# A change to a kernel

A Trainium2 kernel in raw Bass. Each change is traced through the code before it is run; then its result is given, and at the end why.

## The kernel

This version passes the check below. Parts that the changes do not touch are left out, as marked.

~~~python
from contextlib import ExitStack
from itertools import zip_longest
import concourse.bass as bass
from concourse import mybir
from concourse.alu_op_type import AluOpType as ALU
F32 = mybir.dt.float32
BF16 = mybir.dt.bfloat16
I32 = mybir.dt.int32
ACT = mybir.ActivationFunctionType
AX_X = mybir.AxisListType.X
P = 128
DM = 256
T = 256
TC = T // P
FC = DM // P
# ... lines 16 to 21 left out
N_EXP = 64
TOP = 6
CAP = 96
FF = 128
SHARED = 512
BIG = 1e30
LAMBDA_INIT = 0.8 - 0.6
def past(b, n):
    return True if not isinstance(b, int) else b >= n
def opens(a):
    return isinstance(a.n, int) and a.n == 0
def held(eng, count):
    if isinstance(count, int):
        return count
    register = eng.alloc_register()
    eng.reg_mov(register, count)
    return register
# ... lines 39 to 41 left out
        base = (at - lag) % 3
        self.slot = (base + shift) % 3
        self.turn = (self.n - base) // 3 if isinstance(t, int) else None
        self.on = not isinstance(t, int) or 0 <= self.n < n_batches
# ... lines 46 to 48 left out
def run_stage(eng, step, n_batches, lags, shift, begin):
    first = next(f for f in range(lags + 3, lags + 6) if (n_batches - f) % 3 == 0)
    for t in range(begin, first):
        whole(step(lambda lag, t=t: At(t, t, lag, n_batches, shift)))
    with eng.Fori(0, (n_batches - first) // 3) as i:
        for r in range(3):
            def at_lag(lag, r=r):
                a = At(i * 3 + (first + r), first + r, lag, n_batches, shift)
                a.turn = i + (first + r - lag - (first + r - lag) % 3) // 3
                return a
            whole(step(at_lag))
def run_both(eng, self_step, cross_step, n_batches, self_lags, cross_lags):
    shift = n_batches % 3
    run_stage(eng, self_step, n_batches, self_lags, 0, 0)
    for t in range(self_lags):
        ending = self_step(lambda lag, t=n_batches + t: At(t, t, lag, n_batches, 0))
        opening = cross_step(lambda lag, t=t: At(t, t, lag, n_batches, shift))
        for _ in zip_longest(ending, opening):
            pass
# ... lines 68 to 74 stand in the diff
    RM = RK + NP
    SCALE = HD ** -0.5
# ... lines 77 to 79 left out
    N_TOK = n_batches * T
    STACK_LOADS = []
    for is_q in (True, False):
        part_of = [pair[0 if is_q else 1] for pair in PAIRS]
        at = 0
# ... lines 85 to 99 left out
    KEYS = ctxT_in.shape[1]
    E = 2
    D = HD // E
    NGR = 8
# ... lines 104 to 108 left out
    QW, KW = E * T, E * KEYS
# ... lines 110 to 116 stand in the diff
        at = 0
        while at < len(part_of):
            n_run = 1
            while at + n_run < len(part_of) and part_of[at + n_run] == part_of[at] + n_run:
# ... lines 121 to 130 left out
    with ExitStack() as ctx:
        def sb(label, shape, dt=F32):
            return ctx.enter_context(nc.sbuf_tensor(f"att_{label}", shape, dt))
        sems = []
        def sem(label):
            sems.append(nc.alloc_semaphore(f"att_{label}"))
            return sems[-1]
# ... lines 138 to 142 left out
        p_k = ctx.enter_context(nc.psum_tensor("self_p_k", [P, 512], F32))
# ... lines 144 to 150 left out
        o_bias = sb("o_bias", [P, TC, DM])
# ... lines 152 to 158 stand in the diff
        qkb = sb("qkb", [P, 2, 2, T])
# ... lines 160 to 191 left out
        e_bias = sb("cross_e_bias", [P, TC, N_EXP])
        lam_in = sb("cross_lam_in", [P, 4, 8])
        lam_pr = sb("cross_lam_pr", [P, 2, 8])
# ... lines 195 to 206 stand in the diff
        cqk = qk[:, :, :, :].rearrange("p z c n -> p (z c n)")[:, 0:QW + KW]
# ... lines 208 to 224 left out
        x2T = sb("cross_x2T", [P, 3, FC, T])
        gate_e = sb("cross_gate_e", [P, TC, N_EXP])
        gate_1 = sb("cross_gate_1", [P, TC, N_EXP])
        gate = sb("cross_gate", [P, TC, N_EXP])
        gate_b = sb("cross_gate_b", [P, TC, N_EXP + 2])
# ... lines 230 to 251 stand in the diff
        s_pj = sem("projection_in_psum")
# ... lines 253 to 285 left out
        s_y = sem("y_ready")
# ... lines 287 to 293 stand in the diff
        c_x = [sem(f"cross_x_loaded{p}") for p in range(3)]
# ... lines 295 to 318 left out
        c_exp = sem("cross_probs_ready")
# ... lines 320 to 337 left out
        c_lg = sem("cross_logits_in_psum")
# ... lines 339 to 356 stand in the diff
        block = ctx.enter_context(nc.Block())
        @block.sync
        def _(sp):
# ... lines 360 to 374 left out
            def cross_loads():
                loads = [(w_q[:, :, :, :].rearrange("p f c m -> p f (c m)"), CW["q"].rearrange("(f p) m -> p f m", p=P)),
                         (w_k[:, :, :, :].rearrange("p f c m -> p f (c m)"), CW["k"].rearrange("(f p) m -> p f m", p=P)),
                         (cb_proj[:, :], CW["proj_bias"]),
# ... lines 379 to 385 stand in the diff
                for dst, src in loads:
                    sp.dma_start(dst, src).then_inc(c_wts, 16)
                assert len(loads) == C_N_LOADS
            def step(at_lag):
                X, A, B, M, S, O, R = (at_lag(lag) for lag in range(7))
                if X.on:
                    if past(X.n, 3):
                        sp.wait_ge(s_vp, X.n - 2)
                    sp.dma_start(xT[:, X.slot, :, :], xT_rows[X.n]).then_inc(s_x[X.slot], 16)
# ... lines 395 to 400 left out
                if B.on:
# ... lines 402 to 408 left out
                    for is_q, row, src_row, m in STACK_LOADS:
                        stack, src = (q_stack, q_src) if is_q else (k_stack, k_src)
                        sp.dma_start(stack[row:row + m, B.slot, :], src[src_row:src_row + m, :])\
                          .then_inc(s_st[B.slot], 16)
                if R.on:
                    sp.wait_ge(s_yb, R.n + 1)
                    sp.dma_start(res_rows[R.n], y_res[:, R.slot, :, :]).then_inc(s_bst[R.slot], 16)
                    if opens(R):
# ... lines 417 to 424 stand in the diff
                        sp.dma_start(rows[O.n], zeros[:, :, :]).then_inc(s_zero, 16)
# ... lines 426 to 444 left out
            def cross_step(at_lag):
                X, A, B, M, S, R, Q = (at_lag(lag) for lag in (0, 1, 2, 3, 4, 6, 7))
# ... lines 447 to 467 left out
                if B.on:
# ... lines 469 to 475 left out
                    for e in range(E):
                        q_src = cq_dram[B.slot][e].rearrange("t (d h) n -> (t d) (h n)", h=NH)
                        k_src = ck_dram[B.slot][e].rearrange("t (d h) n -> (t d) (h n)", h=NH)
                        for is_q, row, src_row, m in C_STACK_LOADS:
                            stack, src, n = (q_stack, q_src, T) if is_q else (k_stack, k_src, KEYS)
# ... lines 481 to 485 left out
                if R.on:
                    sp.wait_ge(c_r2, R.n + 1)
                    sp.dma_start(yT_out[R.n], x2T[:, R.slot, :, :]).then_inc(c_tst[R.slot], 16)
# ... lines 489 to 493 left out
                                     cnmaxT[k * E * NH:(k + 1) * E * NH, M.slot, :]).then_inc(c_mr[M.slot], 16)
# ... lines 495 to 500 stand in the diff
                    sp.wait_ge(c_wts, 16)
                    sp.wait_ge(c_lo, n_lo)
                    if past(A.n, 3):
                        sp.wait_ge(c_st[A.slot], 16 * C_N_ST * A.turn)
# ... lines 505 to 510 left out
            sp.wait_ge(s_zero, 16 * len(moe) * (n_batches + 1))
# ... lines 512 to 514 left out
            for p in range(3):
# ... lines 516 to 521 stand in the diff
            def scores(S, g):
                if g or past(S.n, 1):
                    pe.wait_ge(s_exp, NG * S.n + g)
                if g == 0:
                    pe.wait_ge(s_mr[S.slot], 16 * NP * (S.turn + 1))
# ... lines 527 to 756 left out
            def cross_step(at_lag):
# ... lines 758 to 764 left out
                if opens(A):
                    pe.wait_ge(c_wts, 16 * C_N_LOADS)
                    pe.wait_ge(c_init, C_N_INIT)
# ... lines 768 to 774 stand in the diff
                        pe.wait_ge(c_v, 2 * (A.n - 1))
# ... lines 776 to 841 left out
                if B.on:
# ... lines 843 to 849 stand in the diff
                    mm.then_inc(c_vp, 1)
# ... lines 851 to 879 left out
                if M.on:
                    n_nmp = held(pe, M.n + 1)
                    pe.wait_ge(c_init, C_N_INIT)
                    pe.wait_ge(c_nmp, n_nmp)
# ... lines 884 to 890 stand in the diff
# ... lines 891 to 913 left out
                if R.on:
# ... lines 915 to 931 stand in the diff
            run_both(pe, step, cross_step, n_batches, LAGS, C_LAGS)
        @block.scalar
        def _(act):
            act.wait_ge(s_wp, 48)
            act.activation(identb[:, :], ident[:, :], ACT.Copy).then_inc(s_init, 1)
            def exp(S, g):
# ... lines 938 to 940 left out
                act.activation(probs[:, g % 4, :], p_sc[:, :, :].rearrange("p b n -> p (b n)"), ACT.Exp,
                               scale=SCALE).then_inc(s_exp, 1)
# ... lines 943 to 1053 left out
            def cross_step(at_lag):
# ... lines 1055 to 1069 left out
                if R.on:
                    act.wait_ge(c_sh, R.n + 1)
                    if past(R.n, 3):
                        act.wait_ge(c_stored[R.slot], 16 * R.turn)
# ... lines 1074 to 1077 left out
                    for c in range(TC):
                        ins = act.activation(y_sb[:, R.slot, c, :], y_sum[:, c, :], ACT.Identity,
                                             bias=shift[:, c:c + 1], scale=crstd[:, c:c + 1])
                    ins.then_inc(c_y, 1)
                if A.on and not shared(A):
                    copy_k(A)
# ... lines 1084 to 1091 stand in the diff
                if R.on:
                    act.wait_ge(c_r2p, R.n + 1)
                    if past(R.n, 3):
                        act.wait_ge(c_lg, R.n - 2)
                        act.wait_ge(c_tst[R.slot], 16 * R.turn)
                    act.activation(x2T[:, R.slot, :, :].rearrange("p f n -> p (f n)"), p_q[:, :], ACT.Copy).then_inc(c_r2, 1)
# ... lines 1098 to 1167 left out
        def _(dve):
# ... lines 1169 to 1290 left out
            def choose(R):
                c = 5 * R.n
                n_biased = held(dve, c + 3)
                dve.wait_ge(c_init, C_N_INIT)
                dve.wait_ge(c_gc, n_biased)
                for tc in range(TC):
                    ins = dve.max(top_v[:, tc, :], gate_b[:, tc, :])
                ins.then_inc(c_gc, 1)
                n_top = held(dve, c + 4)
                dve.wait_ge(c_init, C_N_INIT)
                dve.wait_ge(c_gc, n_top)
                for tc in range(TC):
                    ins = dve.match_replace(without[:, tc, :], top_v[:, tc, :], gate_b[:, tc, :], -BIG)
                ins.then_inc(c_gc, 1)
# ... lines 1305 to 1311 stand in the diff
                dve.wait_ge(c_mask, Q.n + 1)
                dve.tensor_tensor(gate_m[:, :, :], gate[:, :, :], mask[:, :, :], ALU.mult).then_inc(c_gm, 1)
                dve.wait_ge(c_gm, c + 1)
                dve.tensor_reduce(gate_s[:, :], gate_m[:, :, :], AX_X, ALU.add).then_inc(c_gm, 1)
                dve.wait_ge(c_gm, c + 2)
                dve.tensor_scalar(gate_s1[:, :], gate_s[:, :], 1e-20, None, ALU.add).then_inc(c_gm, 1)
# ... lines 1318 to 1320 left out
                if past(Q.n, 3):
                    dve.wait_ge(c_pst[Q.slot], 16 * Q.turn)
                for tc in range(TC):
# ... lines 1324 to 1364 stand in the diff
                if M.on:
# ... lines 1366 to 1374 left out
                if S.on:
# ... lines 1376 to 1392 stand in the diff
                    dve.wait_ge(c_red, NGR * (M.n + 1))
# ... lines 1394 to 1417 left out
                if O.on:
                    dve.wait_ge(c_out, O.n + 1)
                    dve.wait_ge(c_res_in[O.slot], 16 * (O.turn + 1))
# ... lines 1421 to 1424 left out
                    dve.tensor_tensor(y_sum[:, :, :].rearrange("p c n -> p (c n)"), p_q[:, :],
                                      x_res[:, O.slot, :, :].rearrange("p c n -> p (c n)"), ALU.add).then_inc(c_sum, 1)
                yield
                if B.on:
                    cross_reduce(B, 2)
# ... lines 1430 to 1436 stand in the diff
                    for c in range(TC):
                        dve.bn_stats(cstats[:, c, :], y_sum[:, c, :]).then_inc(c_ln, 1)
                    n_stats = held(dve, base + 2)
                    dve.wait_ge(c_init, C_N_INIT)
# ... lines 1441 to 1444 left out
                        dve.bn_aggr(cmv[:, c, :], cstats[:, c, :]).then_inc(c_ln, 1)
# ... lines 1446 to 1452 stand in the diff
            def step(at_lag):
                A, O, R = (at_lag(lag) for lag in (1, 5, 6))
                if opens(O):
                    pool.wait_ge(s_wts, 16 * N_LOADS)
                    pool.wait_ge(s_init, N_INIT)
                if R.on:
                    pool.wait_ge(s_y, R.n + 1)
                    if past(R.n, 3):
                        pool.wait_ge(s_bst[R.slot], 16 * R.turn)
# ... lines 1462 to 1491 left out
                if O.on:
# ... lines 1493 to 1497 left out
                    pool.tensor_scalar(var_eps[:, :], mv[:, :, 1], EPS, None, ALU.add).then_inc(s_ve, 1)
# ... lines 1499 to 1501 left out
                if A.on:
                    pool.wait_ge(s_mid, A.n + 1)
                    pool.tensor_tensor(parts[:, :, 2, :, :].rearrange("p z c n -> p z (c n)"),
# ... lines 1505 to 1569 stand in the diff
                    pool.wait_ge(c_ln, n_mv)
                    if past(O.n, 1):
                        pool.wait_ge(c_y, n_y)
                    pool.tensor_scalar(cvar_eps[:, :], cmv[:, :, 1], EPS, None, ALU.add).then_inc(c_ve, 1)
                    pool.tensor_scalar(neg_mean[:, :], cmv[:, :, 0], -1.0, None, ALU.mult).then_inc(c_ve, 1)
                    n_ve = held(pool, 2 * (O.n + 1))
                    pool.wait_ge(c_init, C_N_INIT)
                    pool.wait_ge(c_ve, n_ve)
# ... lines 1578 to 1599 stand in the diff
    ROW = DM + N_EXP
    SK = SHARED // P
    NF = n_batches // 2
# ... lines 1603 to 1617 stand in the diff
    finish_at = {u: f for f, u in enumerate(FINISH)}
    scale_at = {u + 2: f for f, u in enumerate(FINISH)}
    store_at = {u + 3: f for f, u in enumerate(FINISH)}
    x_rows = x2.rearrange("(b c p) d -> b p c d", p=P, c=TC)
# ... lines 1622 to 1625 left out
    with ExitStack() as ctx:
        def sb(label, shape, dt=F32):
            return ctx.enter_context(nc.sbuf_tensor(f"ffn_{label}", shape, dt))
        def sem(label):
            return outer.enter_context(nc.semaphore(f"ffn_{label}"))
        def bank(label):
            return ctx.enter_context(nc.psum_tensor(f"ffn_{label}", [P, 512], F32))
        ident = sb("ident", [P, P])
# ... lines 1634 to 1639 stand in the diff
        x_sb = sb("x_sb", [P, 3, TC, DM])
        xg = sb("xg", [CAP, NX, EJ, ROW])
# ... lines 1642 to 1656 left out
        shift = sb("shift", [P, 3, FT])
# ... lines 1658 to 1665 stand in the diff
        s_g = [sem(f"tokens_gathered{p}") for p in range(NX)]
# ... lines 1667 to 1690 left out
        def _(sp):
            for dst, src in ((ident[:, :], C["ident"]),
# ... lines 1693 to 1700 stand in the diff
                        sp.wait_ge(s_hp, 2 * (t - 2))
                    sp.dma_start(xT[:, t % 3, :, :], x2T[t]).then_inc(s_x[t % 3], 16)
# ... lines 1703 to 1727 left out
        def _(pe):
            pe.wait_ge(s_w, 48)
            for u in range(END):
# ... lines 1731 to 1772 left out
                if u in out_at:
# ... lines 1774 to 1777 left out
                    for j in range(EJ):
# ... lines 1779 to 1784 stand in the diff
                t, second = u // 2, u % 2
                if u in hidden_at:
                    k = hidden_at[u]
# ... lines 1788 to 1809 left out
        def _(dve):
            dve.memset(xg[:, :, :, :], 0.0).then_inc(s_z, 1)
            dve.memset(neg_half[:, :], -0.5).then_inc(s_z, 1)
            for u in range(END):
# ... lines 1814 to 1825 left out
                if not second and 1 <= t <= n_batches:
                    b = t - 1
                    dve.wait_ge(s_yp, b + 1)
                    dve.tensor_tensor(acc[:, b * TC * DM:(b + 1) * TC * DM], p_y[:, :],
                                      x_sb[:, b % 3, :, :].rearrange("p c n -> p (c n)"), ALU.add).then_inc(s_y, 1)
                if u in out_at:
# ... lines 1832 to 1834 left out
                    if k >= 3:
                        for j in range(EJ):
                            dve.wait_ge(s_add[j], 16 * (k - 2))
                    for j in range(EJ):
# ... lines 1839 to 1844 stand in the diff
                    dve.wait_ge(s_y, 2 * (f + 1))
                    if f >= 3:
                        dve.wait_ge(s_o, f - 2)
                    dve.tensor_tensor(r_sb[:, f % 3, :, :].rearrange("p c n -> p (c n)"),
                                      both[:, f % 2, :, :].rearrange("p c n -> p (c n)"),
                                      acc[:, f * FT * DM:(f + 1) * FT * DM], ALU.add).then_inc(s_sum, 1)
# ... lines 1851 to 1853 left out
                    for c in range(FT):
                        ins = dve.bn_stats(stats[:, c, :], r_sb[:, f % 3, c, :])
                    ins.then_inc(s_st, 1)
# ... lines 1857 to 1859 left out
                    for c in range(FT):
                        ins = dve.bn_aggr(mv[:, f % 3, c, :], stats[:, c, :])
                    ins.then_inc(s_mv, 1)
# ... lines 1863 to 1869 stand in the diff
                    out=xg[:, k % NX, j, :], out_offset=None, in_=x2[:, :],
                    in_offset=bass.IndirectOffsetOnAxis(ap=slots[:, e:e + 1], axis=0),
                    bounds_check=n_tok - 1, oob_is_err=False).then_inc(s_g[k % NX], 16)
            def add(k, j):
# ... lines 1874 to 1876 left out
                pool.indirect_dma_start(
                    out=moe[j][:, :], out_offset=bass.IndirectOffsetOnAxis(ap=slots[:, e:e + 1], axis=0),
                    in_=ye[:, k % 3, j, :], in_offset=None, bounds_check=n_tok + CAP - 1, oob_is_err=True,
                    compute_op=ALU.add).then_inc(s_add[j], 16)
            for u in range(END):
                if u in gather_at:
                    k = gather_at[u]
# ... lines 1884 to 1889 stand in the diff
                    k = add_at[u]
                    pool.wait_ge(s_ye, k + 1)
                    add(k, 0)
# ... lines 1893 to 1900 left out
                if u in finish_at:
# ... lines 1902 to 1908 left out
                    pool.tensor_scalar(neg_mean[:, :], mv[:, f % 3, :, 0], -1.0, None, ALU.mult).then_inc(s_ve, 1)
# ... lines 1910 to 1914 left out
def program(nc, A, out):
    x = A["x"]
    n_tok = x.shape[0]
    n_batches = n_tok // T
    W = {k: {n[len(k) + 1:]: a for n, a in A.items() if n.startswith(k + "_")} for k in ("self", "cross", "ffn", "const")}
    x1 = nc.dram_tensor("x1", [n_tok, DM], F32, kind="Internal").ap()
# ... lines 1921 to 1932 stand in the diff
    out = {"x": a["x"].reshape(-1, DM)}
    out["x_by_feature"] = a["x"].transpose(0, 2, 1).reshape(-1, T)
    out["ctx_by_feature"] = a["ctx_1024"].transpose(0, 2, 1).reshape(-1, a["ctx_1024"].shape[1])
# ... lines 1936 to 1955 left out
    freqs = np.power(f32(10000.0), np.arange(0, HD, 2, dtype=f32) / f32(HD)).astype(f32)
    angles = (np.arange(T, dtype=f32)[:, None] * freqs[None]).astype(f32).astype(np.float64)
    out["const_cos"] = np.repeat(np.cos(angles).astype(f32).T, NH, 0)
# ... lines 1959 to 1965 stand in the diff
# ... lines 1966 to 1969 left out
    A = {n[3:]: nc.dram_tensor(n, v.shape, mybir.dt.from_np(v.dtype), kind="ExternalInput").ap()
         for n, v in arrays.items()}
    n_tok = A["x"].shape[0]
# ... lines 1973 to 1976 left out
~~~

## The check

Each version is built for the chip and then run in the instruction-level simulator with its race detector on. The run must end, and the outputs must be finite and agree with the reference within bounds. A version can fail by a data race, a semaphore race, a deadlock, NaN or inf, wrong values, a read of memory that it has not written, or a refusal by the build. The simulator fills memory that was never written with NaN and refuses most reads of bytes that still belong to an earlier tile.

## Change 1, to the kernel above

~~~diff
--- before.py
+++ after.py
@@ -68,7 +68,7 @@
     run_stage(eng, cross_step, n_batches, cross_lags, shift, self_lags)
     for t in range(n_batches, n_batches + cross_lags):
         whole(cross_step(lambda lag, t=t: At(t, t, lag, n_batches, shift)))
-def attention(nc, n_batches, x_in, xT_in, W, ctxT_in, CW, consts, y_out, res_out, z_out, yT_out, table, moe):
+def attention(nc, n_batches, x_in, xT_in, W, ctxT_in, CW, consts, y_out, res_out, z_out, yT_out, counts_out, moe):
     LAGS = 6
     NR = 2
     RK = 6 * HD
@@ -110,7 +110,7 @@
     C_SCALE = D ** -0.5
     EARLY = 3
     C_N_LOADS = 12 + TC
-    C_N_INIT = 9
+    C_N_INIT = 5
     C_STACK_LOADS = []
     for is_q in (True, False):
         part_of = [pair[0 if is_q else 1] for pair in PAIRS]
@@ -152,7 +152,6 @@
         next_bias = sb("next_bias", [P, TC, DM])
         neg_half = sb("neg_half", [P, TC])
         zeros = sb("zeros", [P, TC, DM])
-        spare = sb("spare_rows", [CAP, N_EXP], I32)
         cos_t = sb("cos_t", [P, T])
         sin_t = sb("sin_t", [P, T])
         xT = sb("xT", [P, 3, FC, T])
@@ -195,12 +194,9 @@
         lam_e = sb("cross_lam_e", [P, 2])
         lam_n = sb("cross_lam_n", [P, 1])
         lam_1 = sb("cross_lam_1", [P, 1])
-        earlier_f = sb("cross_earlier_f", [P, P])
-        earlier = sb("cross_earlier", [P, P], BF16)
-        everyone = sb("cross_everyone", [P, P], BF16)
+        until_f = sb("cross_until_f", [P, P])
+        until = sb("cross_until", [P, P], BF16)
         ones = sb("cross_ones", [P, P], BF16)
-        e_number_f = sb("cross_e_number_f", [1, N_EXP])
-        e_number = sb("cross_e_number", [P, N_EXP], BF16)
         cx_sb = xT
         cxT = sb("cross_xT", [P, FC, T])
         ctxT = sb("cross_ctxT", [P, 3, FC, KEYS])
@@ -230,22 +226,16 @@
         top_v = sb("cross_top_v", [P, TC, 8])
         without = sb("cross_without", [P, TC, N_EXP + 2])
         mask = sb("cross_mask", [P, TC, N_EXP], BF16)
-        mask_sum = sb("cross_mask_sum", [P, N_EXP], BF16)
-        key = sb("cross_key", [P, TC, N_EXP])
-        key_8 = sb("cross_key_8", [P, TC, 8])
-        slot_i = sb("cross_slot_i", [P, 3, TC, TOP], I32)
+        counts = sb("cross_counts", [N_EXP, 3, T], BF16)
         gate_m = sb("cross_gate_m", [P, TC, N_EXP])
         gate_s = sb("cross_gate_s", [P, TC])
         gate_s1 = sb("cross_gate_s1", [P, TC])
         gate_r = sb("cross_gate_r", [P, TC])
         prob = sb("cross_prob", [P, 3, TC, N_EXP])
-        tok_f = sb("cross_tok_f", [P, TC])
-        tok_i = sb("cross_tok_i", [P, 3, TC], I32)
         s_wp = sem("projection_weights_loaded")
         s_cs = sem("angles_loaded")
         s_wts = sem("other_weights_loaded")
-        s_sp = sem("spare_rows_ready")
-        s_zero = sem("sums_and_table_cleared")
+        s_zero = sem("sums_cleared")
         s_init = sem("init_done")
         s_x = [sem(f"x_loaded{p}") for p in range(3)]
         s_res_in = [sem(f"residual_loaded{p}") for p in range(3)]
@@ -287,7 +277,6 @@
         s_yb = sem("y_biased")
         s_stored = [sem(f"y_stored{p}") for p in range(3)]
         s_bst = [sem(f"biased_y_stored{p}") for p in range(3)]
-        s_table = sem("table_cleared")
         c_wts = sem("cross_weights_loaded")
         c_init = sem("cross_init_done")
         c_lam = sem("cross_lambda_chain")
@@ -339,18 +328,13 @@
         c_ge = sem("cross_gate_exp_ready")
         c_gc = sem("cross_gate_chain")
         c_mask = sem("cross_mask_ready")
-        c_pos = sem("cross_positions_in_psum")
-        c_key = sem("cross_positions_read")
-        c_k8 = sem("cross_slots_sorted")
+        c_pos = sem("cross_counts_in_psum")
+        c_cnt = sem("cross_counts_ready")
         c_gm = sem("cross_gate_sum_chain")
-        c_msum = sem("cross_mask_summed")
         c_prob = sem("cross_prob_ready")
-        c_slot = sem("cross_slots_ready")
-        c_tok = sem("cross_tokens_ready")
-        c_tk = sem("cross_token_chain")
         c_tst = [sem(f"cross_x2T_stored{p}") for p in range(3)]
         c_pst = [sem(f"cross_prob_stored{p}") for p in range(3)]
-        c_scat = [sem(f"cross_slots_scattered{p}") for p in range(3)]
+        c_cst = [sem(f"cross_counts_stored{p}") for p in range(3)]
         c_ones = sem("cross_k_rows_of_ones")
         def shared(A):
             return isinstance(A.n, int) and A.n < 4
@@ -379,7 +363,7 @@
                          (cw_v[:, :, :], CW["v"].rearrange("(f p) m -> p f m", p=P)),
                          (cw_o[:, :, :], CW["o"].rearrange("(k p) m -> p k m", p=P)),
                          (w_r[:, :, :], CW["r"].rearrange("(f p) e -> p f e", p=P)),
-                         (earlier_f[:, :], consts["earlier"])]
+                         (until_f[:, :], consts["until"])]
                 loads += [(lam_in[:, n, :], CW["lam"][n:n + 1, :].to_broadcast([P, 8])) for n in range(4)]
                 loads += [(e_bias[:, c, :], CW["e_bias"].to_broadcast([P, N_EXP])) for c in range(TC)]
                 loads += [(cv_bias[:, :], CW["v_bias"])]
@@ -417,8 +401,6 @@
                         cross_loads()
                 if O.on:
                     if opens(O):
-                        sp.wait_ge(s_sp, 1)
-                        sp.dma_start(table.rearrange("(c e) o -> c (e o)", e=N_EXP), spare[:, :]).then_inc(s_table, 16)
                         for m in moe:
                             sp.dma_start(m[N_TOK:N_TOK + CAP, :], zeros[0:CAP, 0, :]).then_inc(s_zero, 16)
                     for rows in moe_rows:
@@ -495,6 +477,8 @@
                 if Q.on:
                     sp.wait_ge(c_prob, Q.n + 1)
                     sp.dma_start(cy_rows[Q.n][:, :, DM:DM + N_EXP], prob[:, Q.slot, :, :]).then_inc(c_pst[Q.slot], 16)
+                    sp.wait_ge(c_cnt, Q.n + 1)
+                    sp.dma_start(counts_out[Q.n], counts[:, Q.slot, :]).then_inc(c_cst[Q.slot], 16)
                 yield
                 if A.on:
                     n_lo = held(sp, A.n + 1)
@@ -516,6 +500,7 @@
                 sp.wait_ge(c_stored[p], 16 * len(range((p - n_batches) % 3, n_batches, 3)))
                 sp.wait_ge(c_pst[p], 16 * len(range((p - n_batches) % 3, n_batches, 3)))
                 sp.wait_ge(c_tst[p], 16 * len(range((p - n_batches) % 3, n_batches, 3)))
+                sp.wait_ge(c_cst[p], 16 * len(range((p - n_batches) % 3, n_batches, 3)))
         @block.tensor
         def _(pe):
             pe.wait_ge(s_wp, 48)
@@ -768,7 +753,7 @@
                 if A.on:
                     pe.wait_ge(c_x[A.slot], 16 * (A.turn + 1))
                     if R.on and past(R.n, 1):
-                        pe.wait_ge(c_key, R.n)
+                        pe.wait_ge(c_cnt, R.n)
                     if past(A.n, 3):
                         pe.wait_ge(c_mT, A.n - 2)
                     elif past(A.n, 2):
@@ -843,7 +828,7 @@
                     if A.on:
                         pe.wait_ge(c_qe, 2 * (A.n + 1))
                     elif R.on:
-                        pe.wait_ge(c_key, R.n)
+                        pe.wait_ge(c_cnt, R.n)
                     for f in range(FC):
                         mm = pe.matmul(p_k[0:KEYS, 0:DM], ctxT[:, B.slot, f, :], cw_v[:, f, :],
                                        start=(f == 0), stop=(f == FC - 1))
@@ -884,7 +869,7 @@
                     if B.on:
                         pe.wait_ge(c_v, 2 * (B.n + 1))
                     elif R.on and past(R.n, 1):
-                        pe.wait_ge(c_key, R.n)
+                        pe.wait_ge(c_cnt, R.n)
                     for c in range(TC):
                         mm = pe.transpose(p_k[0:NP * E * NH, c * P // 2:(c + 1) * P // 2].bitcast(BF16),
                                           cnmax_parts[:, c, :, :].rearrange("p t u -> p (t u)"), identb[:, :])
@@ -915,17 +900,11 @@
                     if M.on:
                         pe.wait_ge(c_mT, M.n + 1)
                     elif past(R.n, 1):
-                        pe.wait_ge(c_key, R.n)
+                        pe.wait_ge(c_cnt, R.n)
                     pe.wait_ge(c_mask, R.n + 1)
-                    if past(R.n, 1):
-                        pe.wait_ge(c_msum, 2 * R.n)
-                    for tc in range(TC):
-                        out = p_k[:, tc * N_EXP:(tc + 1) * N_EXP]
-                        pe.matmul(out, earlier[:, :], mask[:, tc, :], start=True, stop=False)
-                        if tc == 1:
-                            pe.matmul(out, everyone[:, :], mask[:, 0, :], start=False, stop=False)
-                        pe.matmul(out, everyone[:, :], mask_sum[:, :], start=False, stop=False)
-                        mm = pe.matmul(out, ones[:, :], e_number[:, :], start=False, stop=True)
+                    pe.matmul(p_k[0:N_EXP, 0:P], mask[:, 0, :], until[:, :], start=True, stop=True)
+                    pe.matmul(p_k[0:N_EXP, P:T], mask[:, 0, :], ones[:, :], start=True, stop=False)
+                    mm = pe.matmul(p_k[0:N_EXP, P:T], mask[:, 1, :], until[:, :], start=False, stop=True)
                     mm.then_inc(c_pos, 1)
                 if S.on:
                     cross_values(S, 7)
@@ -1084,8 +1063,8 @@
                 yield
                 if opens(X):
                     act.wait_ge(c_wts, 16 * C_N_LOADS)
-                    act.activation(earlier[:, :], earlier_f[:, :], ACT.Copy, scale=float(N_EXP)).then_inc(c_init, 1)
-                    act.wait_ge(c_lam, 3)
+                    act.activation(until[:, :], until_f[:, :], ACT.Copy).then_inc(c_init, 1)
+                    act.wait_ge(c_lam, 2)
                     act.activation(lam_e[:, :], lam_e[:, :], ACT.Exp).then_inc(c_lam, 1)
                 if S.on:
                     cross_exp(S, 2)
@@ -1305,7 +1284,6 @@
                 dve.wait_ge(c_gc, c + 5)
                 if past(R.n, 1):
                     dve.wait_ge(c_pos, R.n)
-                    dve.wait_ge(c_msum, 2 * R.n)
                 dve.tensor_scalar(mask[:, :, :], without[:, :, 0:N_EXP], -BIG, None, ALU.is_equal).then_inc(c_mask, 1)
             def weights(Q):
                 c = 4 * Q.n
@@ -1324,41 +1302,25 @@
                     ins = dve.tensor_scalar(prob[:, Q.slot, tc, :], gate_m[:, tc, :], gate_r[:, tc:tc + 1], None,
                                             ALU.mult)
                 ins.then_inc(c_prob, 1)
-            def positions(R):
+            def copy_counts(R):
                 dve.wait_ge(c_pos, R.n + 1)
-                dve.tensor_tensor(key[:, :, :], p_k[:, 0:TC * N_EXP].rearrange("p (c e) -> p c e", c=TC),
-                                  mask[:, :, :], ALU.mult).then_inc(c_key, 1)
-            def sort_slots(Q):
-                n_key = held(dve, Q.n + 1)
-                dve.wait_ge(c_init, C_N_INIT)
-                dve.wait_ge(c_key, n_key)
-                for tc in range(TC):
-                    ins = dve.max(key_8[:, tc, :], key[:, tc, :])
-                ins.then_inc(c_k8, 1)
-                dve.wait_ge(c_k8, Q.n + 1)
-                if past(Q.n, 3):
-                    dve.wait_ge(c_scat[Q.slot], 16 * TC * TOP * Q.turn)
-                dve.tensor_scalar(slot_i[:, Q.slot, :, :], key_8[:, :, 0:TOP], 1.0, None, ALU.subtract)\
-                   .then_inc(c_slot, 1)
+                if past(R.n, 3):
+                    dve.wait_ge(c_cst[R.slot], 16 * R.turn)
+                dve.tensor_copy(counts[:, R.slot, :], p_k[0:N_EXP, 0:T]).then_inc(c_cnt, 1)
             def cross_step(at_lag):
                 X, B, M, S, O, R, Q = (at_lag(lag) for lag in (0, 2, 3, 4, 5, 6, 7))
                 if opens(X):
-                    dve.memset(everyone[:, :], float(N_EXP)).then_inc(c_init, 1)
                     dve.memset(ones[:, :], 1.0).then_inc(c_init, 1)
-                    dve.memset(mask_sum[:, :], 0.0).then_inc(c_init, 1)
                     dve.memset(gate_b[:, :, N_EXP:N_EXP + 2], BIG).then_inc(c_init, 1)
-                    dve.memset(e_number[:, :], 0.0).then_inc(c_lam, 1)
                     dve.wait_ge(c_wts, 16 * C_N_LOADS)
                     dve.tensor_tensor(lam_pr[:, :, :], lam_in[:, 0:4:2, :], lam_in[:, 1:4:2, :], ALU.mult).then_inc(c_lam, 1)
-                    dve.wait_ge(c_lam, 2)
+                    dve.wait_ge(c_lam, 1)
                     dve.tensor_reduce(lam_e[:, :], lam_pr[:, :, :], AX_X, ALU.add).then_inc(c_lam, 1)
                 if B.on and not past(B.n, 3):
                     dve.wait_ge(s_sc, NG * (n_batches - 2 + B.n))
                     dve.memset(k_stack[P // 4:P // 2, B.slot, 0:NH * KEYS + KPAD], 1.0).then_inc(c_ones, 1)
                 if M.on:
                     cross_reduce(M, EARLY)
-                if Q.on:
-                    sort_slots(Q)
                 if O.on:
                     cross_normalise(O, 3)
                 yield
@@ -1376,17 +1338,15 @@
                     cross_normalise(S, 0)
                 yield
                 if opens(X):
+                    dve.wait_ge(c_lam, 3)
+                    dve.tensor_tensor(lam_n[:, :], lam_e[:, 1:2], lam_e[:, 0:1], ALU.subtract).then_inc(c_lam, 1)
                     dve.wait_ge(c_lam, 4)
-                    dve.tensor_tensor(lam_n[:, :], lam_e[:, 1:2], lam_e[:, 0:1], ALU.subtract).then_inc(c_lam, 1)
+                    dve.tensor_scalar(lam_n[:, :], lam_n[:, :], LAMBDA_INIT, None, ALU.subtract).then_inc(c_lam, 1)
                     dve.wait_ge(c_lam, 5)
-                    dve.tensor_scalar(lam_n[:, :], lam_n[:, :], LAMBDA_INIT, None, ALU.subtract).then_inc(c_lam, 1)
+                    dve.tensor_scalar(lam_1[:, :], lam_n[:, :], 1.0, None, ALU.add).then_inc(c_lam, 1)
                     dve.wait_ge(c_lam, 6)
-                    dve.tensor_scalar(lam_1[:, :], lam_n[:, :], 1.0, None, ALU.add).then_inc(c_lam, 1)
-                    dve.wait_ge(c_lam, 7)
                     dve.tensor_scalar(cv_bias[:, :], cv_bias[:, :], lam_1[:, 0:1], None, ALU.mult).then_inc(c_init, 1)
                     dve.tensor_scalar(cw_o[:, :, :], cw_o[:, :, :], 1.0 - LAMBDA_INIT, None, ALU.mult).then_inc(c_init, 1)
-                    dve.wait_ge(c_tk, 1)
-                    dve.tensor_copy(e_number[0:1, :], e_number_f[0:1, :]).then_inc(c_init, 1)
                 if M.on:
                     cross_reduce(M, EARLY + 4)
                     chain = 3 * M.n
@@ -1430,7 +1390,7 @@
                 if S.on:
                     cross_normalise(S, 2)
                 if R.on:
-                    positions(R)
+                    copy_counts(R)
                 if O.on:
                     dve.wait_ge(c_sum, O.n + 1)
                     base = 4 * O.n
@@ -1446,7 +1406,6 @@
             run_both(dve, step, cross_step, n_batches, LAGS, C_LAGS)
         @block.gpsimd
         def _(pool):
-            pool.iota(spare[:, :], pattern=[[0, N_EXP]], base=N_TOK, channel_multiplier=1).then_inc(s_sp, 1)
             pool.wait_ge(s_cs, 32)
             cos2 = cos_t[:, :].unsqueeze(1).to_broadcast([P, 2, T])
             sin2 = sin_t[:, :].unsqueeze(1).to_broadcast([P, 2, T])
@@ -1505,65 +1464,17 @@
                                        qk_rest[:, :, :, :].rearrange("p z c n -> p z (c n)"),
                                        parts[:, :, 1, :, :].rearrange("p z c n -> p z (c n)"), ALU.subtract)\
                         .then_inc(s_lo, 1)
-            def scatter(Q, at):
-                for x in at:
-                    tc, k = x // TOP, x % TOP
-                    pool.indirect_dma_start(
-                        out=table[:, :], out_offset=bass.IndirectOffsetOnAxis(
-                            ap=slot_i[:, Q.slot, tc, k:k + 1], axis=0),
-                        in_=tok_i[:, Q.slot, tc:tc + 1], in_offset=None, bounds_check=N_EXP * CAP - 1,
-                        oob_is_err=False).then_inc(c_scat[Q.slot], 16)
-            def scatter_in_round(Q, S, g, at):
-                if S.on:
-                    n_exp = held(pool, NGR * S.n + g + 1)
-                    pool.wait_ge(c_init, C_N_INIT)
-                    pool.wait_ge(c_exp, n_exp)
-                scatter(Q, at)
             def cross_step(at_lag):
-                X, A, S, O, R, Q = (at_lag(lag) for lag in (0, 1, 4, 5, 6, 7))
-                if opens(X):
-                    pool.iota(e_number_f[:, :], pattern=[[1, N_EXP]], base=1, channel_multiplier=0,
-                              allow_small_or_imprecise_dtypes=True).then_inc(c_tk, 1)
-                    pool.iota(tok_f[:, :], pattern=[[P, TC]], base=-T, channel_multiplier=1,
-                              allow_small_or_imprecise_dtypes=True).then_inc(c_init, 1)
-                if opens(Q):
-                    pool.wait_ge(s_table, 16)
-                    pool.wait_ge(c_init, C_N_INIT)
-                if Q.on:
-                    pool.tensor_scalar(tok_f[:, :], tok_f[:, :], float(T), None, ALU.add).then_inc(c_tk, 1)
-                    n_tk, n_scat = held(pool, Q.n + 2), held(pool, 16 * TC * TOP * Q.turn)
-                    n_now = held(pool, Q.n + 1)
-                    pool.wait_ge(c_init, C_N_INIT)
-                    pool.wait_ge(c_tk, n_tk)
-                    if past(Q.n, 3):
-                        pool.wait_ge(c_scat[Q.slot], n_scat)
-                    pool.tensor_copy(tok_i[:, Q.slot, :], tok_f[:, :]).then_inc(c_tok, 1)
-                    if S.on:
-                        n_exp = held(pool, NGR * S.n + 1)
-                    pool.wait_ge(c_init, C_N_INIT)
-                    pool.wait_ge(c_tok, n_now)
-                    pool.wait_ge(c_slot, n_now)
-                    if S.on:
-                        pool.wait_ge(c_exp, n_exp)
-                    scatter(Q, range(0, 1))
-                    scatter_in_round(Q, S, 1, range(1, 3))
-                yield
+                A, O = (at_lag(lag) for lag in (1, 5))
                 if A.on:
                     pool.wait_ge(c_hi, A.n + 1)
                     if past(A.n, 1):
                         pool.wait_ge(c_lo, A.n)
                     pool.tensor_tensor(cqk_rest[:, :], cqk[:, :], cparts[:, 0, :], ALU.subtract).then_inc(c_rest, 1)
-                if Q.on:
-                    scatter_in_round(Q, S, 2, range(3, 4))
-                    scatter_in_round(Q, S, 3, range(4, 6))
-                    scatter_in_round(Q, S, 4, range(6, 7))
                 yield
                 if A.on:
                     pool.wait_ge(c_mid, A.n + 1)
                     pool.tensor_tensor(cparts[:, 2, :], cqk_rest[:, :], cparts[:, 1, :], ALU.subtract).then_inc(c_lo, 1)
-                if Q.on:
-                    scatter_in_round(Q, S, 5, range(7, 9))
-                    scatter_in_round(Q, S, 6, range(9, 10))
                 if O.on:
                     n_mv, n_y = held(pool, 4 * (O.n + 1)), held(pool, O.n)
                     pool.wait_ge(c_init, C_N_INIT)
@@ -1578,22 +1489,11 @@
                     pool.tensor_tensor(crstd[:, :], cvar_eps[:, :], neg_half[:, :], ALU.pow).then_inc(c_rs, 1)
                     pool.wait_ge(c_rs, O.n + 1)
                     pool.tensor_tensor(shift[:, :], neg_mean[:, :], crstd[:, :], ALU.mult).then_inc(c_sh, 1)
-                if R.on:
-                    pool.wait_ge(c_mask, R.n + 1)
-                    pool.wait_ge(c_pos, R.n + 1)
-                    for tc in range(TC):
-                        if tc:
-                            pool.wait_ge(c_msum, 2 * R.n + tc)
-                        pool.tensor_tensor(mask_sum[:, :], mask_sum[:, :], mask[:, tc, :], ALU.add).then_inc(c_msum, 1)
-                if Q.on:
-                    scatter_in_round(Q, S, 7, range(10, 12))
             run_both(pool, step, cross_step, n_batches, LAGS, C_LAGS)
-            for p in range(3):
-                pool.wait_ge(c_scat[p], 16 * TC * TOP * len(range((p - n_batches) % 3, n_batches, 3)))
     nc.all_engine_barrier()
     nc.clear_and_free_semaphores(sems)
     nc.all_engine_barrier()
-def feed_forward(nc, outer, n_batches, W, C, x2, x2T, table, moe, out):
+def feed_forward(nc, outer, n_batches, W, C, x2, x2T, counts, moe, out):
     n_tok = n_batches * T
     EJ = 2
     N_PAIRS = N_EXP // EJ
@@ -1603,15 +1503,21 @@
     FT = 2 * TC
     NX = 6
     NW = 4
-    GATHER = [k * 9 // 8 for k in range(N_PAIRS)]
+    GROUPS = P // n_batches
+    OF_GROUP = N_EXP // GROUPS
+    N_COUNTS = GROUPS + 2
+    PREFIX, META = 1, 3
+    GATHER = [k * 9 // 8 + 4 for k in range(N_PAIRS)]
+    SLOTS = [max(META, k + 1) for k in range(N_PAIRS)]
     LAST_Y = 2 * n_batches
-    FINISH = [LAST_Y + 1 - (NF - 1 - f) * 4 // 3 for f in range(NF)]
+    FINISH = [LAST_Y + 1 - (NF - 1 - f) * 5 // 4 for f in range(NF)]
     END = LAST_Y + 6
     gather_at = {u: k for k, u in enumerate(GATHER)}
-    turn_at = {u + 4: k for k, u in enumerate(GATHER)}
-    hidden_at = {u + 5: k for k, u in enumerate(GATHER)}
-    out_at = {u + 6: k for k, u in enumerate(GATHER)}
-    add_at = {u + 7: k for k, u in enumerate(GATHER)}
+    slots_at = {u: [k for k in range(N_PAIRS) if SLOTS[k] == u] for u in set(SLOTS)}
+    turn_at = {u + 3: k for k, u in enumerate(GATHER)}
+    hidden_at = {u + 4: k for k, u in enumerate(GATHER)}
+    out_at = {u + 5: k for k, u in enumerate(GATHER)}
+    add_at = {u + 6: k for k, u in enumerate(GATHER)}
     weights_at = {u + 1: k for k, u in enumerate(GATHER)}
     rows_at = {u - 3: f for f, u in enumerate(FINISH)}
     both_at = {u - 1: f for f, u in enumerate(FINISH)}
@@ -1634,6 +1540,21 @@
         sw1 = sb("sw1", [P, FC, SHARED])
         sw2 = sb("sw2", [P, SK, DM])
         slots = sb("slots", [CAP, N_EXP], I32)
+        steps = sb("steps", [P, CAP + 4])
+        blocks = sb("blocks", [P, P])
+        count = sb("counts", [P, OF_GROUP, T], BF16)
+        own_n = sb("own_counts", [P, OF_GROUP])
+        first = sb("first_slots", [P, OF_GROUP])
+        beyond = sb("slots_beyond", [P, OF_GROUP])
+        from_first = sb("from_first", [P, OF_GROUP, CAP], BF16)
+        from_beyond = sb("from_beyond", [P, OF_GROUP, CAP], BF16)
+        in_batch = sb("in_batch", [P, OF_GROUP, CAP], BF16)
+        facts = sb("batch_facts", [P, OF_GROUP, 3], BF16)
+        left = sb("slots_left", [CAP, N_EXP])
+        none = sb("no_token", [CAP, N_EXP])
+        base = sb("first_tokens", [CAP, N_EXP])
+        at_most = sb("at_most", [CAP, T], BF16)
+        slots_f = sb("slots_f", [CAP, N_EXP])
         acc = sb("x_plus_shared", [P, n_batches * TC * DM])
         w1 = sb("w1", [P, NW, EJ, FC, FF])
         w2 = sb("w2", [P, NW, EJ, DM])
@@ -1658,8 +1579,16 @@
         neg_half = sb("neg_half", [P, FT])
         p_xg, p_he, p_y, p_ye = (bank(f"p{n}") for n in range(4))
         p_h = ctx.enter_context(nc.psum_tensor("ffn_ph", [P, 2, 512], F32))
+        p_cnt = ctx.enter_context(nc.psum_tensor("ffn_pcnt", [P, 2, 512], F32))
         s_w = sem("weights_loaded")
-        s_tb = sem("table_loaded")
+        s_cl = sem("counts_loaded")
+        s_cc = sem("first_slot_chain")
+        s_pre = sem("first_slots_in_psum")
+        s_meta = sem("batches_of_slots_in_psum")
+        s_bc = sem("first_token_chain")
+        s_cp = sem("counts_of_slots_in_psum")
+        s_sf = sem("slots_counted")
+        s_sl = sem("slots_ready")
         s_z = sem("rows_cleared")
         s_x = [sem(f"x_loaded{p}") for p in range(3)]
         s_we = [sem(f"expert_weights_loaded{p}") for p in range(NW)]
@@ -1693,8 +1622,13 @@
                              (sw1[:, :, :], W["sw1"].rearrange("(f p) m -> p f m", p=P)),
                              (sw2[:, :, :], W["sw2"].rearrange("(k p) m -> p k m", p=P))):
                 sp.dma_start(dst, src).then_inc(s_w, 16)
-            sp.dma_start(slots[:, :], table.rearrange("(c e) o -> c (e o)", e=N_EXP)).then_inc(s_tb, 16)
             for u in range(-4, END):
+                if u == -3:
+                    sp.dma_start(steps[:, :], C["steps"]).then_inc(s_cl, 16)
+                    sp.dma_start(blocks[:, :], C["blocks"]).then_inc(s_cl, 16)
+                    for g in range(GROUPS):
+                        sp.dma_start(count[g * n_batches:(g + 1) * n_batches, :, :],
+                                     counts[:, g * OF_GROUP:(g + 1) * OF_GROUP, :]).then_inc(s_cl, 16)
                 if u % 2 == 0 and 0 <= u // 2 + 2 < n_batches:
                     t = u // 2 + 2
                     if t >= 3:
@@ -1779,6 +1713,30 @@
                         mm = pe.matmul(p_ye[0:CAP, j * DM:(j + 1) * DM], heT[:, k % 2, j, :], w2[:, k % NW, j, :],
                                        start=True, stop=True)
                     mm.then_inc(s_yep, 1)
+                if u == PREFIX:
+                    pe.wait_ge(s_cl, 16 * N_COUNTS)
+                    pe.wait_ge(s_cc, 1)
+                    pe.matmul(p_ye[:, 0:OF_GROUP], blocks[:, :], own_n[:, :], start=True, stop=True).then_inc(s_pre, 1)
+                if u == META:
+                    pe.wait_ge(s_cc, 9)
+                    for g in range(GROUPS):
+                        if g:
+                            pe.wait_ge(s_meta, g)
+                        of = slice(g * n_batches, (g + 1) * n_batches)
+                        for j in range(OF_GROUP):
+                            at = 64 + 3 * (g * OF_GROUP + j)
+                            mm = pe.matmul(p_ye[0:CAP, at:at + 3], in_batch[of, j, :], facts[of, j, :],
+                                           start=True, stop=True)
+                        mm.then_inc(s_meta, 1)
+                for k in slots_at.get(u, ()):
+                    if k >= 2:
+                        pe.wait_ge(s_sf, k - 1)
+                    for j in range(EJ):
+                        e = k * EJ + j
+                        g, x = e // OF_GROUP * n_batches, e % OF_GROUP
+                        mm = pe.matmul(p_cnt[0:CAP, k % 2, j * T:(j + 1) * T], in_batch[g:g + n_batches, x, :],
+                                       count[g:g + n_batches, x, :], start=True, stop=True)
+                    mm.then_inc(s_cp, 1)
         @block.scalar
         def _(act):
             for u in range(END):
@@ -1839,6 +1797,45 @@
                         ins = dve.tensor_scalar(ye[:, k % 3, j, :], p_ye[0:CAP, j * DM:(j + 1) * DM],
                                                 wcol[:, k % NX, j:j + 1], None, ALU.mult)
                     ins.then_inc(s_ye, 1)
+                if u == PREFIX:
+                    dve.wait_ge(s_cl, 16 * N_COUNTS)
+                    dve.tensor_copy(own_n[:, :], count[:, :, T - 1]).then_inc(s_cc, 1)
+                    dve.memset(facts[:, :, 2], 1.0).then_inc(s_cc, 1)
+                    dve.tensor_copy(facts[:, :, 1], steps[:, CAP:CAP + 1].to_broadcast([P, OF_GROUP])).then_inc(s_cc, 1)
+                    dve.wait_ge(s_pre, 1)
+                    dve.tensor_copy(first[:, :], p_ye[:, 0:OF_GROUP]).then_inc(s_cc, 1)
+                    dve.wait_ge(s_cc, 4)
+                    dve.tensor_tensor(beyond[:, :], first[:, :], own_n[:, :], ALU.add).then_inc(s_cc, 1)
+                    dve.tensor_copy(facts[:, :, 0], first[:, :]).then_inc(s_cc, 1)
+                    number = steps[:, 0:CAP].unsqueeze(1).to_broadcast([P, OF_GROUP, CAP])
+                    dve.tensor_tensor(from_first[:, :, :], number, first[:, :].unsqueeze(2).to_broadcast(
+                        [P, OF_GROUP, CAP]), ALU.is_ge).then_inc(s_cc, 1)
+                    dve.wait_ge(s_cc, 5)
+                    dve.tensor_tensor(from_beyond[:, :, :], number, beyond[:, :].unsqueeze(2).to_broadcast(
+                        [P, OF_GROUP, CAP]), ALU.is_ge).then_inc(s_cc, 1)
+                    dve.wait_ge(s_cc, 8)
+                    dve.tensor_tensor(in_batch[:, :, :], from_first[:, :, :], from_beyond[:, :, :], ALU.subtract)\
+                       .then_inc(s_cc, 1)
+                if u == META:
+                    fact = p_ye[0:CAP, 64:64 + 3 * N_EXP].rearrange("p (e m) -> p e m", m=3)
+                    dve.wait_ge(s_meta, GROUPS)
+                    dve.tensor_scalar(left[:, :], fact[:, :, 0], -1.0, steps[0:CAP, CAP + 1:CAP + 2], ALU.mult, ALU.add)\
+                       .then_inc(s_bc, 1)
+                    dve.tensor_scalar(none[:, :], fact[:, :, 2], steps[0:CAP, CAP + 3:CAP + 4],
+                                      steps[0:CAP, CAP + 2:CAP + 3], ALU.mult, ALU.add).then_inc(s_bc, 1)
+                    dve.wait_ge(s_bc, 2)
+                    dve.tensor_tensor(base[:, :], none[:, :], fact[:, :, 1], ALU.add).then_inc(s_bc, 1)
+                    dve.wait_ge(s_bc, 3)
+                for k in slots_at.get(u, ()):
+                    dve.wait_ge(s_cp, k + 1)
+                    for j in range(EJ):
+                        e = k * EJ + j
+                        ins = dve.tensor_scalar(at_most[:, :], p_cnt[0:CAP, k % 2, j * T:(j + 1) * T],
+                                                left[:, e:e + 1], base[:, e:e + 1], ALU.is_le, ALU.add,
+                                                accum_out=slots_f[:, e:e + 1])
+                    ins.then_inc(s_sf, 1)
+                    dve.wait_ge(s_sf, k + 1)
+                    dve.tensor_copy(slots[:, k * EJ:(k + 1) * EJ], slots_f[:, k * EJ:(k + 1) * EJ]).then_inc(s_sl, 1)
                 if u in finish_at:
                     f = finish_at[u]
                     dve.wait_ge(s_both, f + 1)
@@ -1863,7 +1860,6 @@
         @block.gpsimd
         def _(pool):
             pool.wait_ge(s_z, 2)
-            pool.wait_ge(s_tb, 16)
             def gather(k, j):
                 e = k * EJ + j
                 pool.indirect_dma_start(
@@ -1884,6 +1880,7 @@
                     if k >= NX:
                         pool.wait_ge(s_gp, k - NX + 1)
                         pool.wait_ge(s_wc, k - NX + 1)
+                    pool.wait_ge(s_sl, k + 1)
                     gather(k, 0)
                     gather(k, 1)
                 if u in add_at:
@@ -1921,12 +1918,12 @@
     x1_res = nc.dram_tensor("x1_with_bias", [n_tok, DM], F32, kind="Internal").ap()
     x2 = nc.dram_tensor("x2_and_gates", [n_tok, DM + N_EXP], F32, kind="Internal").ap()
     x2T = nc.dram_tensor("x2_by_feature", [n_batches, P, FC, T], F32, kind="Internal").ap()
-    table = nc.dram_tensor("slot_table", [N_EXP * CAP, 1], I32, kind="Internal").ap()
+    counts = nc.dram_tensor("token_counts", [n_batches, N_EXP, T], BF16, kind="Internal").ap()
     moe = [nc.dram_tensor(f"expert_sums{j}", [n_tok + CAP, DM], F32, kind="Internal").ap() for j in range(2)]
     with ExitStack() as outer:
         attention(nc, n_batches, x, A["x_by_feature"], W["self"], A["ctx_by_feature"], W["cross"], W["const"],
-                  x1, x1_res, x2, x2T, table, moe)
-        feed_forward(nc, outer, n_batches, W["ffn"], W["const"], x2, x2T, table, moe, out)
+                  x1, x1_res, x2, x2T, counts, moe)
+        feed_forward(nc, outer, n_batches, W["ffn"], W["const"], x2, x2T, counts, moe, out)
 def laid_out(inputs):
     import numpy as np
     a = {n: np.asarray(v) for n, v in inputs.items()}
@@ -1959,7 +1956,12 @@
     out["const_sin"] = np.repeat(np.sin(angles).astype(f32).T, NH, 0)
     out["const_ident"] = np.eye(P, dtype=f32)
     at = np.arange(P)
-    out["const_earlier"] = (at[:, None] < at[None]).astype(f32)
+    out["const_until"] = (at[:, None] <= at[None]).astype(f32)
+    nb = a["x"].shape[0]
+    out["const_blocks"] = ((at[:, None] // nb == at[None] // nb) & (at[:, None] < at[None])).astype(f32)
+    n_tok = out["x"].shape[0]
+    out["const_steps"] = np.concatenate([np.broadcast_to(np.arange(CAP, dtype=f32), (P, CAP)),
+                                         np.stack([T * (at % nb), at, n_tok - T + at, T - n_tok - at], 1)], 1).astype(f32)
     return {n: np.ascontiguousarray(v) for n, v in out.items()}
 def kernel(**inputs):
     import numpy as np
~~~

### Trace

1. Hunks in order.
   - `attention` takes `counts_out` in place of `table`; `C_N_INIT` goes from 9 to 5.
   - SBUF: `spare`, `everyone`, `e_number`, `mask_sum`, `key`, `slot_i`, `tok_*` go; `until` and `counts [N_EXP, 3, T]` come.
   - Semaphores: `c_cnt` and `c_cst` replace `c_key`, `c_k8`, `c_msum`, `c_slot`, `c_tok`, `c_tk`, `c_scat`; `s_sp` and `s_table` go.
   - SP stores counts and drains `c_cst`. PE puts counts in `p_k[0:64, 0:256]`. ACT makes `until`. DVE renumbers `c_lam` and adds `copy_counts`. Pool loses all scatters and one `yield`.
   - `feed_forward`: new schedules, `p_cnt` (2 banks), the PREFIX, META and slots stages, `s_sl` gating gathers. Host: `until`, `blocks`, `steps`.

2. `c_init` count. Increments now: ACT's `until` 1, DVE `ones` 2, `gate_b` 3, `cv_bias` 4, `cw_o` 5. The removed ones are `everyone`, `mask_sum`, `e_number`, `tok_f`: 9 - 4 = 5. `C_N_LOADS` stays, since `until_f` replaces `earlier_f` one for one.

3. `c_lam` chain: product gives 1; the wait at 1, then the reduce gives 2; ACT waits 2, exp gives 3; DVE waits 3 and gives 4, waits 4 and gives 5, waits 5 and gives 6, waits 6 for `cv_bias`. Each wait names the immediately preceding producer, so no gap and no unreachable value.

4. Counting matmuls. `mask[:, 0, :]` is [128, 64] and `until` [128, 128], so `p_k[0:64, 0:128]` is the inclusive count. Columns 128:256 get `ones` with start=True, then `until` with start=False. Does the second start destroy the first half? By the Trainium skill's PSUM page, it clears written bits, not data, and the first group never accumulates again. The third matmul finds the bits of its own columns set and adds. Counts reach 256 at most, exact in bf16.

5. `p_k` and `mask` reuse. Each PE wait on `c_key` becomes `c_cnt`, incremented by the sole DVE read of those columns. `mask` is rewritten after `c_pos >= R.n`; Pool's read, covered by `c_msum`, no longer exists. DVE's remaining read in `weights(Q)` is on the writing queue, and DVE waits `c_gm >= c + 1` behind it before the rewrite.

6. `counts` slots. DVE waits `c_cst[R.slot] >= 16 * R.turn`; SP waits `c_cnt >= Q.n + 1` and stores once per batch with +16. Third use of a slot, turn 2: 32, both former stores. The end drains every store before the barrier, so the FFN read of the DRAM counts is ordered.

7. Removed Pool waits. `scatter_in_round` waited on `c_exp`, `c_slot`, `s_table` only for scatters. `cqk_rest` still follows `c_hi` and `c_lo`, `cparts[:, 2]` follows `c_mid`, the normalisation follows `c_ln` and `c_y`. The lost `yield` moves Pool's cross subtraction one interleave place earlier in `run_both`; the self chunks beside it are partly left out. Self A is on only at t=0 there, cross A from t=1. No printed line makes a cycle.
   - `s_sp` before the zero stores only covered `spare`: the iota was Pool's first instruction, so it never ordered `zeros`.

8. FFN sizes. The batch count is not printed; a value of 32 gives GROUPS 4, OF_GROUP 16, N_COUNTS 6, END 70. Partition starts 0, 32, 64, 96 are legal row positions by the skill's tensor page. PSUM: four single banks + 2 + 2 = 8 exactly. New SBUF is about 20 KiB per partition (`count` 8192, three [16, 96] bf16 arrays 9216, the rest near 3 KiB); the total cannot be formed.

9. PREFIX, u=1. Six loads give `s_cl` 96 = 16 * 6. `own_n` gives `s_cc` 1; PE waits 1 and fills `p_ye[:, 0:16]`; DVE copies after `s_pre`, `s_cc` 4. `beyond` 5, `facts0` 6, `from_first` 7, `from_beyond` 8 (after 5), `in_batch` 9 (after 8). `blocks[p, q]` selects the same group with p < q: an exclusive prefix over batches.
   - Is `first` safe in bf16 facts? A batch holding a slot below 96 has first at most 95, exact; larger values are multiplied by zero. Batch starts 256*b up to 7936 are exact too.

10. META, u=3. Columns run from 64 to 64+189+3 = 256, inside the bank. The skill warns that different row tiles may not write one bank at once; PE waits `s_meta >= g` before each new group. DVE waits all groups, then `s_bc` 2 and 3. The next use of `p_ye` is `out_at` at u=9; is it behind DVE's read? k=2's matmul at u=3 waits `s_sf >= 1`, incremented after `base`. Closed.

11. Slots. SLOTS is 3, 3, 3, 4, ..., 32. k=0 and 1 use banks 0 and 1; k=2 waits `s_sf` 1, k=31 waits 30. DVE waits `s_cp >= k + 1`. The pair k=7 to 8 changes row group but also bank. Both DVE writes of `at_most` within a pair are dead data on one queue; across pairs `s_sf` separates them. `slots_f` to I32 follows `s_sf >= k + 1`.

12. Formula. With the accumulator starting at `base` and summing `count <= left`, a valid slot gives 256*b plus the number of tokens whose inclusive count is at most s - first: the wanted token. An empty slot has count 0 and left = s, so 256 + n_tok - 256 + s = n_tok + s, inside `n_tok + CAP - 1` and skipped by the gather.
    - Would `base` instead be added to every element? The Trainium skill does not say how the second op relates to the accumulator; this remains the main unknown. `accum_out` is F32, so the sum is not low precision.

13. Gates and schedule. Pool waits `s_sl >= k + 1`; GATHER[31] = 38 after SLOTS[31] = 32. Last add at 44, first rows at 47 - 3 = 44. Finish offsets 0, 1, 2, 3, 5 are distinct; store 68 < 70. PE's u=3 wait on `s_sf` 1 needs DVE's k=0, which needs PE's `s_meta` for all groups and `s_cp` 1, already issued. No cycle.

14. Forecast. Counts, waits, banks and index arithmetic agree. The riskiest new access is the `p_ye` META region with four row tiles, closed by `pe.wait_ge(s_meta, g)` and `s_sf`. Residual doubt lies in the accumulator semantics, the space total and unseen interleaving. A pass is expected.

Verdict before the run: it passes the check (chance of passing: 77 in 100).

### Result

The version failed with a data race.

~~~text
RaceCondition: Single-core race (core 0)
WRITE(ffn_at_most) without proper synchronization with prior op WRITE(ffn_at_most) which is DVE instruction #2433, but this WRITE is only synchronized with DVE instructions through #2432.
Prior Instruction I-15316 : DVE TensorScalarPtr wait:S[ffn_counts_of_slots_in_psum]>=1 out=[dt.bfloat16@ffn_at_most_set:[[256, 96], [1, 256]], dt.float32@ffn_slots_f_set:[[64, 96], [1, 1]]] in=[dt.float32@ffn_pcnt_set:[[1024, 96], [1, 256]], dt.float32@ffn_slots_left_set:[[64, 96], [1, 1]], dt.float32@ffn_first_tokens_set:[[64, 96], [1, 1]]] op0=AluOpType.is_le reverse0=False op1=AluOpType.add reverse1=False apply_transpose=False is_tensor_scalar_addr=False is_scalar_tensor_tensor=False is_tensor_tensor_scan=False negate_second_output=False 
Current Instruction I-15317 : DVE TensorScalarPtr out=[dt.bfloat16@ffn_at_most_set:[[256, 96], [1, 256]], dt.float32@ffn_slots_f_set+1:[[64, 96], [1, 1]]] in=[dt.float32@ffn_pcnt_set+256:[[1024, 96], [1, 256]], dt.float32@ffn_slots_left_set+1:[[64, 96], [1, 1]], dt.float32@ffn_first_tokens_set+1:[[64, 96], [1, 1]]] op0=AluOpType.is_le reverse0=False op1=AluOpType.add reverse1=False apply_transpose=False is_tensor_scalar_addr=False is_scalar_tensor_tensor=False is_tensor_tensor_scan=False negate_second_output=False  update:S[ffn_slots_counted]++1
~~~

## Trying a fix

The message sets DVE instruction #2433, which writes `ffn_at_most` and `slots_f` column 0 after `ffn_counts_of_slots_in_psum` >= 1, against the next one, which writes all 256 columns of `ffn_at_most` again and `slots_f` column 1. These are j=0 and j=1 of pair k=0. DVE is known complete only through #2432: `ins.then_inc(s_sf, 1)` is attached to j=1 alone, and `dve.wait_ge(s_sf, k + 1)` stands behind both. The change's `at_most[:, :]` output set this off. Step 11 excused it as dead data on one queue, but queue order does not finish the first write. A repair needs a wait or an explicit drain between the two, or disjoint outputs. One half of `at_most` per j keeps every count; reuse by the next pair is already behind the `s_sf` wait.

~~~diff
--- before.py
+++ after.py
@@ -1554,5 +1554,5 @@
         none = sb("no_token", [CAP, N_EXP])
         base = sb("first_tokens", [CAP, N_EXP])
-        at_most = sb("at_most", [CAP, T], BF16)
+        at_most = sb("at_most", [CAP, EJ, T], BF16)
         slots_f = sb("slots_f", [CAP, N_EXP])
         acc = sb("x_plus_shared", [P, n_batches * TC * DM])
@@ -1831,5 +1831,5 @@
                     for j in range(EJ):
                         e = k * EJ + j
-                        ins = dve.tensor_scalar(at_most[:, :], p_cnt[0:CAP, k % 2, j * T:(j + 1) * T],
+                        ins = dve.tensor_scalar(at_most[:, j, :], p_cnt[0:CAP, k % 2, j * T:(j + 1) * T],
                                                 left[:, e:e + 1], base[:, e:e + 1], ALU.is_le, ALU.add,
                                                 accum_out=slots_f[:, e:e + 1])
~~~

The two writes of a pair now fall in disjoint halves, and the next pair rewrites them only after DVE has waited for `s_sf >= k + 1`, raised by the later of the two. No semaphore value moves. The extra cost is 512 bytes per partition, on a space total that cannot be formed. What remains is what the race hid: whether `base` starts the accumulator, and the waits of the later gathers, adds and finishing stages. These weigh moderately. Chance of passing: 83 in 100.

The patched version passed the check.

The pass bears out that separate halves of `at_most` end the race, and the agreeing outputs cover the later stages that the forecast doubted; the patched version was not run on a chip. The patch cures the overlap within a pair, adds no wait and keeps the whole change. It gives up 512 bytes per partition.

## Why change 1 failed

The deciding rule behind the message: when two DVE instructions write the same bytes, the second must be ordered after the first by a wait or an explicit drain, although both stand on one queue. Before the change neither `at_most` nor this loop existed, so nothing had protected these writes.

On a chip (not run) no harm follows: no printed line reads `at_most`, and only the accumulated column in `slots_f` is used.

The trace in hindsight. Step 11 went wrong. It found the pair and closed it with "Both DVE writes of `at_most` within a pair are dead data on one queue". It assumed that dead data and one queue satisfy the race detector. That detector compares accesses and waits, and does not ask whether a value is read later. Other printed DVE loops with no wait between their trips write separate slices, as in `top_v[:, tc, :]` and `cstats[:, c, :]`.

The same step's "across pairs `s_sf` separates them" is right, and should have raised the question of what separates the writes inside a pair.

Step 14's "Counts, waits, banks and index arithmetic agree" fails with it as far as the waits go. The accumulator doubt of step 12 is settled for the simulator: the patched version keeps those operands and its outputs agree with the reference. Step 5's "on the writing queue" does not by itself order a write after a read either; DVE's wait on `c_gm` behind that read does, and the patched version leaves those lines as they are and passes. Step 7 misplaces two of the removed waits: `scatter_in_round` waited on `c_init` and `c_exp`, while `c_slot` and `s_table` were waited on in Pool's `cross_step`; the failure does not turn on this.

To carry over. When an added loop of DVE instructions writes an output, even one that nothing reads, such as the main output beside `accum_out`, check that trips with no wait between them write different bytes, since this race detector reports one DVE write over another even where the bytes are never read.
